# A change to a kernel

A Trainium2 kernel in raw Bass. Each change is traced through the code before it is run; then its result is given, and at the end why.

## The inputs

From the reference program:

~~~python
kernel_name = 'mk_macaron_d1_jaxref_r4_24a286'
~~~

The reference program's inputs, by name, type and shape:

~~~text
L0_attn_x: float32 [2, 2048, 256]
L0_attn_Wq: float32 [256, 256]
L0_attn_bq: float32 [256]
L0_attn_Wk: float32 [256, 256]
L0_attn_bk: float32 [256]
L0_attn_Wv: float32 [256, 256]
L0_attn_bv: float32 [256]
L0_attn_Wo: float32 [256, 256]
L0_attn_bo: float32 [256]
L0_ffn_gate_w: float32 [16, 256]
L0_ffn_Wg: float32 [16, 512, 256]
L0_ffn_Wu: float32 [16, 512, 256]
L0_ffn_Wd: float32 [16, 256, 512]
L0_ffn_Ws_g: float32 [512, 256]
L0_ffn_Ws_u: float32 [512, 256]
L0_ffn_Ws_d: float32 [256, 512]
~~~

## The kernel

This version passes the check below. Parts that the changes do not touch are left out, as marked.

~~~python
from contextlib import ExitStack
import numpy as np
B, S, D = 2, 2048, 256
N = B * S
P = 128
NT = N // P
TPB = S // P
NQ = NT // 4
E, F = 16, 512
CAP = S * 2 // E
H, HD = 16, 16
VW = HD + 1
DC = D // P
FC = F // P
ROW = D + E
WQ = 16
EPS = 1e-5
# ... lines 18 to 23 stand in the diff
        self.sem, self.by, self.base, self.total = sem, by, 0, 0
    def part(self, ins, amount):
        ins.then_inc(self.sem, amount)
        self.total += amount
    def done(self, ins):
        self.part(ins, self.by)
# ... lines 30 to 32 left out
    def at(self, n):
        return self.sem, self.base + n * self.by
    def wait(self, eng, n):
        if n > 0:
            eng.wait_ge(*self.at(n))
class Steps:
    def __init__(self, sem, names):
        self.sem, self.names, self.K = sem, names, len(names)
        self.at = {n: k for k, n in enumerate(names)}
# ... lines 42 to 46 left out
    def wait(self, eng, name, i, d=0):
        v = self.value(name, i, d)
        if isinstance(v, int) and v <= 0:
            return
        eng.wait_ge(self.sem, v)
    def done(self, ins, name):
        assert self.names[self.next] == name, (self.names[self.next], name)
        self.next = (self.next + 1) % self.K
        ins.then_inc(self.sem, 1)
    def skip(self, eng, i, names):
        first = self.at[names[0]]
# ... lines 58 to 71 left out
class Program:
    def __init__(self, nc, ins, out):
        import concourse.bass as bass
        from concourse import mybir
        self.nc, self.bass, self.ins, self.out = nc, bass, ins, out
# ... lines 77 to 79 left out
        def dram(name, shape):
            return nc.dram_tensor(name, shape, self.f32, kind="Internal").ap()
        self.x1 = dram("x_after_ffn1", [N, D])
# ... lines 83 to 86 left out
    def counter(self, name, by=1):
        if name not in self.signals:
            self.signals[name] = Signal(self.own.sem(name), by)
        return self.signals[name]
    def region(self, st, name, size):
        at = self.nc.sbuf_base + -self.nc.sbuf_base % 32
        st.sb(name, [P, size // 4])
        assert self.nc.sbuf_base == at + size
        return lambda n_, shape, dt, off=0: self.nc.alloc_sbuf_tensor_at(
            f"{name}_{n_}_{self.nc.next_id()}", shape, dt, offset=at + off)
    def settle(self, eng):
        eng.sem_inc(self.settled, 1)
    def scope(self):
# ... lines 100 to 102 left out
        st.sb = lambda name, shape, dt=self.f32: st.enter_context(nc.sbuf_tensor(tag + name, shape, dt))
        st.ps = lambda name, shape, dt=self.f32: st.enter_context(nc.psum_tensor(tag + name, shape, dt))
# ... lines 105 to 107 left out
    def load_stack(self, eng, dst, a, head, sem):
        tab, ds = self.qk[a], self.bass.ds
        for lo, n in ((0, 2 * HD), (2 * HD, HD)) if a == 0 else ((0, HD), (HD, 2 * HD)):
            eng.dma_start(dst[lo:lo + n, :].bitcast(self.f32), tab[ds(head * (2 * HD), n), :]).then_inc(sem, 16)
    def product3(self, pe, out, w_hi, w_lo, x_hi, x_lo, start, stop):
        pe.matmul(out, w_hi, x_hi, start=start, stop=False)
        pe.matmul(out, w_hi, x_lo, start=False, stop=False)
        return pe.matmul(out, w_lo, x_hi, start=False, stop=stop)
    def load_constants(self, st):
        nc, ALU = self.nc, self.ALU
        self.ident = st.sb("ident", [P, P])
# ... lines 119 to 122 left out
        route = st.sb("route", [P, P + G + 8 + 1 + B * E + P])
# ... lines 124 to 127 left out
        self.pick = route[:, P + G + 9:P + G + 9 + B * E]
        self.same_expert = route[:, P + G + 9 + B * E:]
        self.bits = st.sb("bits", [P, NBITS], self.i32)
        self.powers = st.sb("powers", [P, NBITS])
        self.gate = st.sb("gate", [P, DC, 7 * 2 * E], self.f32r)
        self.eps = st.sb("eps", [P, 1])
        self.tile_of = st.sb("tile_of", [P, TPB, E], self.bf16)
        self.settled = st.sem("settled")
# ... lines 136 to 141 stand in the diff
            @blk.sync
            def _(sp):
                def load_x(q):
                    self.counter(f"x{q}", 16).done(sp.dma_start(self.first_x[:, q, :, :], self.ins["x"].rearrange("(q t p) d -> q p t d", t=4, p=P)[q]))
                load_x(0)
                sp.dma_start(self.ident[:, :], self.ins["c_ident"]).then_inc(s_id, 16)
                sp.dma_start(raw[:, :], self.ins["c_masks"]).then_inc(s_in, 16)
                sp.dma_start(self.bits[:, :], self.ins["c_bits"]).then_inc(s_in, 16)
                sp.dma_start(gate[:, :, :], self.ins["gate_wT"].rearrange("(c p) e -> p c e", p=P)).then_inc(s_gate, 16)
                sp.dma_start(route[:, :], self.ins["c_route"]).then_inc(s_id, 16)
                for q in range(1, EARLY):
# ... lines 153 to 159 left out
            def _(dve):
# ... lines 161 to 164 left out
                for k, m in enumerate((self.tri, self.ones)):
                    dve.tensor_copy(m[:, :], raw[:, k * P:(k + 1) * P])
# ... lines 167 to 169 left out
                at = 3 * 2 * E
                dve.tensor_copy(self.gate[:, :, at:at + E], gate[:, :, :]).then_inc(s_cast, 1)
                dve.wait_ge(s_cast, 2)
# ... lines 173 to 179 stand in the diff
        KN = 6
        with self.scope() as t, nc.Block() as blk:
            KB = 1024
            region = lambda name, size: self.region(t, name, size)
            columns_at = [region(f"columns{h}", 32 * KB) for h in range(2)]
# ... lines 185 to 187 left out
            XT = [columns_at[h]("XT", [P, J, DC, W], f32r) for h in range(2)]
            wts = [weights_at[k]("wts", [P, 6, DC * F], f32r) for k in range(2)]
            xn_all = weights_at[0]("xn", [P, KN, 4, D], f32)
            hT = [hidden_at(f"hT{h}", [P, 2, FC, W], f32r, 16 * KB * h) for h in range(2)]
            assert first == 0 or self.x_at == hidden_base
            xq_all = hidden_at("xq", [P, J, 4, D], f32)
            raw = [t.sb("raw_g", [P, DC, F]), t.sb("raw_u", [P, DC, F]), t.sb("raw_d", [P, FC, D])]
            gl, hf = t.sb("gl", [P, 2, W]), t.sb("hf", [P, 2, W])
            eo = t.sb("eo", [P, 2, 4, D])
            xr = t.sb("xr", [P, 2, 4, ROW])
            wt = t.sb("wt", [P, 2, 4])
# ... lines 199 to 202 left out
            std, rstd, shift = (t.sb(n_, [P, 2, 4]) for n_ in ("std", "rstd", "shift"))
# ... lines 204 to 207 left out
            pD = t.ps("pD", [P, 2, 2, D])
            pX, pC = t.ps("pX", [P, W]), t.ps("pC", [P, W])
# ... lines 210 to 218 left out
            xq = lambda q: (self.first_x if q < first else xq_all)[:, q, :, :]
            xn = lambda q: xn_all[:, q % KN, :, :]
            def weight(k, w, h):
                return wts[k][:, 2 * w + h, :].rearrange("p (c f) -> p c f", c=FC if w == 2 else DC)
            slot = lambda s: 1 if s < J else s % 2
            column = lambda s: s if s < J else s % 2
            sig = self.counter
            s_x = [sig(f"x{q}", 16) for q in range(J)]
            s_raw = [sig(f"raw{w}", 16) for w in range(3)]
            s_stored = [sig(f"stored{k}", 16) for k in range(KN)]
            s_scores = sig("scores_stored", 16 * 4 * B)
            s_res = [sig(f"res{k}", 16) for k in range(2)]
            s_so = [sig(f"shared_out{k}", 16) for k in range(2)]
            s_rows = [sig(f"gathered{k}", 64) for k in range(2)]
            s_sc = [sig(f"scattered{k}", 64) for k in range(2)]
            s_lg, s_lgT = sig("pe_lg"), sig("act_lgT")
            s_LT, s_L, s_turned, s_T, s_G, s_U, s_D, s_tot, s_rpe = (sig("pe_" + n_) for n_ in
                ("LT", "L", "rows", "T", "G", "U", "D", "tot", "route"))
            s_std, s_xn, s_xh, s_ex, s_gelu, s_hh, s_wh = (sig("act_" + n_) for n_ in
                ("std", "xn", "xh", "ex", "gelu", "hh", "wh"))
            s_st6, s_mv, s_rstd, s_shift, s_xl, s_soft, s_rowed, s_mul, s_hl, s_ev, s_wl, s_wt, s_dif, s_cnt, s_v, s_go, s_hot, s_idx = (
# ... lines 240 to 245 stand in the diff
            G = P // WQ
            NG = E // G
            FAR, ROUND = 4096.0, float(3 << 22)
            diag = t.sb("diag", [P, B * E])
            thr, need = t.sb("thr", [P, B, E]), t.sb("need", [P, B, E])
            gt, eq, sel = (t.sb(n_, [P, B, TPB, E], bf16) for n_ in ("gt", "eq", "sel"))
            hi, lo = t.sb("hi", [P, B * TE], bf16), t.sb("lo", [P, B * TE], bf16)
# ... lines 253 to 256 left out
            fits = spare[:, 1, 0:B * TE].rearrange("p (b t e) -> p b t e", b=B, e=E)
# ... lines 258 to 379 left out
            tv, xv, ov = quads(self.table[:, 0:D]), quads(x), quads(out)
# ... lines 381 to 387 left out
            def _(sp):
                def load_x(q):
                    s_x[q].done(sp.dma_start(xq(q), xv[q]))
                def load_weight(e, w):
                    s_wl.wait(sp, 3 * (e - 1) + w + 1)
# ... lines 393 to 404 left out
                for w in range(3):
                    s_wls.wait(sp, w + 1)
                    s_raw[w].done(sp.dma_start(raw[w][:, :, :], expert_src[w][0]))
                with nc.allow_non_contiguous_dma(reason="64-byte rows"):
                    for b in range(B):
                        for j in range(4):
                            s_scores.part(sp.dma_start(self.table[:, D:ROW].rearrange("(b j t p) e -> b j p t e", b=B, t=4, p=P)[b][j],
# ... lines 412 to 415 left out
                    load_weight(1, w)
                for d in range(4, J):
                    load_residual(d)
# ... lines 419 to 424 stand in the diff
                    t_.wait_ge(*s_xn.at(q + 1))
                    s_xh.wait(t_, 2 * (q - 1))
                    s_xl.wait(t_, 2 * (q - 1))
                    for j in range(4):
                        for c in range(DC):
                            m = t_.transpose(pT(q, c)[:, j * P:(j + 1) * P], xn(q)[:, j, c * P:(c + 1) * P], self.ident[:, :])
                    s_LT.done(m)
                def logits(q):
                    t_.wait_ge(*s_xl.at(2 * (q + 1)))
                    b, r = q // 4, q % 4
                    for c in range(DC):
                        for h in range(2):
                            m = t_.matmul(pL(b), self.gate[:, c, (3 - r) * 2 * E:(3 - r) * 2 * E + P], XT[h][:, q, c, :],
                                          start=(r, c, h) == (0, 0, 0), stop=(r, c, h) == (3, DC - 1, 1))
# ... lines 439 to 444 left out
                def side(s, h):
                    if h == "l":
                        turn_logits(1)
                    if (s, h) in search:
                        s_cnt.wait(t_, search[s, h] + 1)
                        s_tot.done(t_.matmul(pC[:, 0:1], self.same_expert[:, :], cnt[:, :], start=True, stop=True))
                    for step in route_pe.get((s, h), []):
                        step(t_)
                def gu(s, f, hook={}):
                    i = s - 1
                    n, k, col = 4 * i + f, slot(i), column(i)
                    if f == 0:
# ... lines 457 to 459 left out
                        else:
                            s_wl.wait(t_, 3 * (i - J) + 2)
                    for w, (ps, user, by) in enumerate(((pG, s_gelu, s_G), (pU, s_mul, s_U))):
                        user.wait(t_, n - 1)
                        for c in range(DC):
                            cols = slice(f * P, (f + 1) * P)
                            m = self.product3(t_, ps(f % 2), weight(k, w, 0)[:, c, cols], weight(k, w, 1)[:, c, cols],
                                              XT[0][:, col, c, :], XT[1][:, col, c, :], c == 0, c == DC - 1)
                            if c == DC - 1:
# ... lines 469 to 501 stand in the diff
                    if item > J:
                        s_xl.wait(t_, 2 * (item - 1) + c + 1)
                    for q in range(4):
                        m = t_.transpose(turned(c)[:, q * P:(q + 1) * P], xr[:, item % 2, q, c * P:(c + 1) * P], self.ident[:, :])
                    s_T.done(m)
# ... lines 507 to 513 left out
                for s in range(1, J + 1):
                    gu(s, 0, {(0, 1): "a"} if s > 1 else {(0, 0): "l"})
                    gu(s, 1, {(0, 1): "b"} if s > 1 else {})
                    if s == 1:
                        t_.wait_ge(*s_soft.at(B))
                        for j in range(4):
                            m = t_.transpose(pX[:, j * P:(j + 1) * P], scores[:, j, :, :, :].rearrange("p b t e -> p (b t e)"),
                                             self.ident[:, :])
# ... lines 522 to 531 left out
                turn(J, 0)
                turn(J, 1)
                for s in range(J + 1, NI + 2):
                    if s <= NI:
                        gu(s, 0)
                        gu(s, 1)
# ... lines 538 to 544 stand in the diff
                        gu(s, 2)
                        gu(s, 3)
            @blk.scalar
            def _(a):
                def deviation(q):
                    a.wait_ge(*s_mv.at(q + 1))
                    s_rstd.wait(a, q - 1)
                    s_std.done(a.activation(std[:, q % 2, :], mv[:, q % 2, :, 1], ACT.Sqrt, bias=self.eps[:, :]))
                def normalize(q):
# ... lines 554 to 557 left out
                    for j in range(4):
                        m = a.activation(xn(q)[:, j, :], xq(q)[:, j, :], ACT.Identity, bias=shift[:, q % 2, j:j + 1],
                                         scale=rstd[:, q % 2, j:j + 1])
                    s_xn.done(m)
                def columns(q):
                    a.wait_ge(*s_LT.at(q + 1))
                    for c in range(DC):
                        s_xh.done(a.activation(XT[0][:, q, c, :], pT(q, c), ACT.Copy))
                def gathered(item):
                    s_U.wait(a, 4 * (item - 1))
                    for c in range(DC):
                        s_T.wait(a, 2 * (item - J) + c + 1)
# ... lines 570 to 578 left out
                def hidden(s, f):
# ... lines 580 to 585 left out
                    if f == 0:
                        s_D.wait(a, 2 * (i - 1))
                    s_hh.done(a.activation(hT[0][:, i % 2, f, :], hf[:, f % 2, :], ACT.Copy))
                def split(item, w):
                    s_raw[w].wait(a, item - J + 2)
# ... lines 591 to 594 left out
                    elif w < 2:
                        s_U.wait(a, 4 * (item - 1))
                    else:
                        s_D.wait(a, 2 * (item - 1))
# ... lines 599 to 615 left out
                a.wait_ge(*s_xn.at(J))
# ... lines 617 to 632 left out
            def _(v):
                def statistics(q):
                    v.wait_ge(*s_x[q].at(1))
# ... lines 636 to 640 left out
                    s_std.wait(v, q - 1)
# ... lines 642 to 646 left out
                def scale(q):
                    v.wait_ge(*s_std.at(q + 1))
                    s_xn.wait(v, q - 1)
# ... lines 650 to 653 left out
                def low_columns(q):
                    for c in range(DC):
                        v.wait_ge(*s_xh.at(2 * q + c + 1))
# ... lines 657 to 679 left out
                def side(s, h):
                    n = search.get((s, h))
                    if n is not None:
                        if n == 0:
                            link(v, v.tensor_copy(cand[:, :], self.bits[:, 0:1]))
                        else:
                            decide(n - 1)
                        s_cnt.done(v.tensor_scalar(ge[:, :], rows[:, :, :].rearrange("p j k -> p (j k)"), cand[:, :].bitcast(f32),
                                                   None, ALU.is_ge, ALU.add, accum_out=cnt[:, :]))
                        if n + 1 < NBITS:
                            link(v, v.tensor_tensor(either[:, :], cand[:, :], self.bits[:, n + 1:n + 2], ALU.bitwise_or))
                    elif hooks.index((s, h)) == NBITS if (s, h) in hooks else False:
                        decide(NBITS - 1)
                    for step in route_dve.get((s, h), []):
                        step(v)
                def mul(s, f):
# ... lines 696 to 699 left out
                    s_hl.wait(v, n - 1)
# ... lines 701 to 705 left out
                def gathered(item):
                    for c in range(DC):
                        v.wait_ge(*s_xh.at(2 * item + c + 1))
                        s_xl.done(v.tensor_tensor(XT[1][:, column(item), c, :], turned(c),
                                                  XT[0][:, column(item), c, :].bitcast(f32), ALU.subtract))
                def evacuate(s, h):
                    d = s - 2
                    k = d % 2
                    if h == 0:
                        if d < J:
                            v.wait_ge(*s_res[k].at(d // 2 + 1))
                        else:
                            s_so[k].wait(v, J // 2)
                            s_sc[k].wait(v, (d - J) // 2)
                            s_wt.wait(v, d - J + 1)
                    v.wait_ge(*s_D.at(2 * d + h + 1))
                    for r in range(2):
                        q = 2 * h + r
                        if d < J:
                            m = v.scalar_tensor_tensor(eo[:, k, q, :], pD[:, h, r, :], 0.5, eo[:, k, q, :], ALU.mult, ALU.add)
# ... lines 726 to 731 stand in the diff
                    s_wt.done(v.tensor_copy(wt[:, item % 2, :].unsqueeze(1), col))
                def split(item, w):
                    s_wh.wait(v, 3 * (item - J + 1) + w + 1)
                    split_lo(v, slot(item), w, s_wl)
# ... lines 736 to 779 left out
                side(J + 1, "a")
# ... lines 781 to 787 left out
                for s in range(J + 1, NI + 2):
                    if s < NI:
                        split(s, 0)
                    if s <= NI:
                        mul(s, 0)
                        mul(s, 1)
                        low(s, 0)
                        low(s, 1)
# ... lines 796 to 802 stand in the diff
                        gate_weights(s)
                        split(s, 2)
                    if s <= NI:
# ... lines 806 to 810 left out
            def _(g):
                def gather(item):
                    k, e = item % 2, item - J
                    if e >= 2:
                        s_T.wait(g, 2 * (e - 1))
                        s_wt.wait(g, e - 1)
                    self.settle(g)
                    rows_ = idx[:, e, :, :].rearrange("p b h -> p (b h)")
                    for q in range(4):
                        s_rows[k].part(g.indirect_dma_start(xr[:, k, q, :], None, self.table[:, :],
                                                            bass.IndirectOffsetOnAxis(rows_[:, q:q + 1], 0)), 16)
                def scatter(item):
                    k, e = item % 2, item - J
                    if e == 0:
                        for n_ in range(2):
                            s_so[n_].wait(g, J // 2)
# ... lines 827 to 834 stand in the diff
                                                          None, compute_op=ALU.add), 16)
                for q in range(J):
                    g.wait_ge(*s_xn.at(q + 1))
                    if q >= KN:
                        s_stored[q % KN].wait(g, 1)
                    s_stored[q % KN].done(g.dma_start(tv[q], xn(q)))
                    if 3 <= q <= 5:
                        s_wh.wait(g, q - 2)
                        split_lo(g, 1, q - 3, s_wls)
                for d in range(J):
                    g.wait_ge(*s_ev.at(2 * (d + 1)))
                    s_so[d % 2].done(g.dma_start(ov[d], eo[:, d % 2, :, :]))
# ... lines 847 to 852 left out
                        gather(J + 1)
                for s in range(J + 1, NI + 2):
                    if J + 1 < s + 1 < NI and s > J:
# ... lines 856 to 863 stand in the diff
        nc, ALU, ACT, bass, AX = self.nc, self.ALU, self.ACT, self.bass, self.AX
        f32, f32r, bf16, sig = self.f32, self.f32r, self.bf16, self.counter
# ... lines 866 to 872 stand in the diff
            xq = t.sb("xq", [P, 3, 4, D])
            xn = t.sb("xn", [P, 2, 4, D])
            st6, mv = t.sb("st6", [P, 2, 4, 6]), t.sb("mv", [P, 2, 4, 2])
            std, rstd, shift = (t.sb(n_, [P, 2, 4]) for n_ in ("std", "rstd", "shift"))
            xT = [self.sk_at(f"xT{h}", [P, 2, DC, W], f32r, (16 + 8 * h) * 1024) for h in range(2)]
            turn_pair = self.sq_at("turns", [P, 2, 4, W], f32, 16 * 1024)
            turn_last = self.rows_at("turns", [P, 4, W], f32, 24 * 1024)
            turns = [turn_pair[:, 0, :, :], turn_pair[:, 1, :, :], turn_last[:, :, :]]
            half = [self.rows_at(f"half{h}", [P, KS, 2, W], f32r, 12 * 1024 * h) for h in range(2)]
            squares = t.sb("squares", [P, 4, W], bf16)
# ... lines 883 to 885 left out
            pX = t.ps("pX", [P, DC, W])
            pQ = t.ps("pQ", [P, 3, W])
            pV = t.ps("pV", [P, 2, 2, D])
# ... lines 889 to 899 stand in the diff
            def _(sp):
                def load(q):
                    s_xn.wait(sp, q - 2)
                    s_x[q % 3].done(sp.dma_start(xq[:, q % 3, :, :], xv[q]))
                def store(n):
                    q, a_ = n // 2, n % 2
                    sp.wait_ge(*s_lo.at(n + 1))
                    bb, cc = q // (J // B), q % (J // B)
                    for part in range(2):
                        for u in range(2):
# ... lines 910 to 922 stand in the diff
                for q in range(J):
                    if q + 3 < J:
                        load(q + 3)
# ... lines 926 to 932 left out
            def _(t_):
                def turn(q):
                    t_.wait_ge(*s_xn.at(q + 1))
                    for c in range(DC):
                        s_xl.wait(t_, 2 * (q - 1) + c + 1)
                        for j in range(4):
                            m = t_.transpose(pX[:, c, j * P:(j + 1) * P], xn[:, q % 2, j, c * P:(c + 1) * P], self.ident[:, :])
                        s_T.done(m)
                def rows(n):
                    q, k = n // 4, n % 4
                    t_.wait_ge(*s_xl.at(2 * (q + 1)))
                    t_.wait_ge(*s_wl.at(1))
                    s_sq.wait(t_, n - 2)
                    for c in range(DC):
                        cols = slice(k * P, (k + 1) * P)
                        m = self.product3(t_, pQ[:, n % 3, :], w[0][:, c, cols], w[1][:, c, cols],
                                          xT[0][:, q % 2, c, :], xT[1][:, q % 2, c, :], c == 0, c == DC - 1)
                    s_Q.done(m)
                def values(q):
                    for r in range(2):
                        s_ve.wait(t_, 2 * (q - 1) + r + 1)
                        for j in range(2):
                            tok = slice((2 * r + j) * P, (2 * r + j + 1) * P)
                            for c in range(DC):
                                m = self.product3(t_, pV[:, r, j, :], xT[0][:, q % 2, c, tok], xT[1][:, q % 2, c, tok],
                                                  w[0][:, c, 2 * D:], w[1][:, c, 2 * D:], c == 0, c == DC - 1)
                        s_V.done(m)
                def norms(q):
                    t_.wait_ge(*s_sq.at(4 * (q + 1)))
                    s_norm.wait(t_, q // 2)
                    for a_ in range(2):
                        at = 64 * a_ + 32 * (q % 2)
# ... lines 965 to 971 stand in the diff
                    if q >= 1:
                        norms(q - 1)
                    rows(4 * q + 1)
                    if q + 1 < J:
                        turn(q + 1)
# ... lines 977 to 981 left out
                s_tt.done(t_.transpose(pN[0:1, 0:P], top[:, :], self.ident[:, :]))
            @blk.scalar
            def _(a):
                def deviation(q):
                    a.wait_ge(*s_mv.at(q + 1))
                    s_rstd.wait(a, q - 1)
                    s_std.done(a.activation(std[:, q % 2, :], mv[:, q % 2, :, 1], ACT.Sqrt, bias=self.eps[:, :]))
                def normalize(q):
                    a.wait_ge(*s_shift.at(q + 1))
                    s_T.wait(a, 2 * (q - 1))
# ... lines 992 to 997 stand in the diff
                    for c in range(DC):
                        a.wait_ge(*s_T.at(2 * q + c + 1))
                        s_xh.done(a.activation(xT[0][:, q % 2, c, :], pX[:, c, :], ACT.Copy))
# ... lines 1001 to 1007 stand in the diff
                    self.s_rows[n % KS].wait(a, n // KS)
                    s_hi.done(a.activation(half[0][:, n % KS, :, :], turns[n % 3][:, 0:2, :], ACT.Copy))
                def value(q):
                    for r in range(2):
                        a.wait_ge(*s_V.at(2 * q + r + 1))
                        dst = self.vres[:, 4 * q + 2 * r:4 * q + 2 * r + 2, 0:H * VW].rearrange("p t (h w) -> p t h w", w=VW)
                        a.wait_ge(*s_clear.at(2))
                        for j in range(2):
# ... lines 1016 to 1027 stand in the diff
                    if q >= 1:
                        high(2 * q - 1)
                    if q + 2 < J:
                        deviation(q + 2)
                    if q + 1 < J:
                        columns(q + 1)
# ... lines 1034 to 1036 left out
                    if q + 2 < J:
                        normalize(q + 2)
                    value(q)
                high(2 * J - 1)
# ... lines 1041 to 1049 stand in the diff
                    s_std.wait(v, q - 1)
                    s_shift.wait(v, q - 1)
                    self.settle(v)
                    for j in range(4):
                        m = v.bn_aggr(mv[:, q % 2, j, :], st6[:, q % 2, j, :])
                    s_mv.done(m)
                def scale(q):
                    v.wait_ge(*s_std.at(q + 1))
                    s_xn.wait(v, q - 1)
                    s_rstd.done(v.reciprocal(rstd[:, q % 2, :], std[:, q % 2, :]))
                    v.wait_ge(*s_rstd.at(q + 1))
                    s_shift.done(v.scalar_tensor_tensor(shift[:, q % 2, :], mv[:, q % 2, :, 0], -1.0, rstd[:, q % 2, :],
                                                        ALU.mult, ALU.mult))
                def low_columns(q):
                    for c in range(DC):
                        v.wait_ge(*s_xh.at(2 * q + c + 1))
                        s_xl.done(v.tensor_tensor(xT[1][:, q % 2, c, :], pX[:, c, :], xT[0][:, q % 2, c, :].bitcast(f32), ALU.subtract))
# ... lines 1067 to 1073 stand in the diff
                        m = v.scalar_tensor_tensor(turns[k][:, to, :], pQ[:, n % 3, :], bias[:, n % 4:n % 4 + 1],
                                                   trig[:, cs, at:at + W], ALU.add, ALU.mult)
                    s_turn.done(m)
                def largest(q):
# ... lines 1078 to 1081 left out
                with nc.allow_low_precision(reason="zeros and ones"):
                    s_set.done(v.tensor_reduce(head_of[:, 0:H], self.ident[:, :].rearrange("p (h w) -> p h w", w=HD // 2), AX.X, ALU.add))
# ... lines 1084 to 1107 left out
                s_flag.done(v.tensor_tensor(prod[:, :], best[:, 0:1], best[:, 1:2], ALU.mult))
# ... lines 1109 to 1111 left out
            @blk.gpsimd
            def _(g):
                s_clear.done(g.memset(zero[:, :], 0.0))
# ... lines 1115 to 1120 stand in the diff
                def turned(n):
                    k = n % 3
                    g.wait_ge(*s_turn.at(2 * (n + 1)))
                    g.tensor_tensor(turns[k][:, 0, :], turns[k][:, 0, :], turns[k][:, 2, :], ALU.subtract)
                    s_y.done(g.tensor_tensor(turns[k][:, 1, :], turns[k][:, 1, :], turns[k][:, 3, :], ALU.add))
                def low(n):
                    g.wait_ge(*s_hi.at(n + 1))
                    s_lo.done(g.tensor_tensor(half[1][:, n % KS, :, :], turns[n % 3][:, 0:2, :],
                                              half[0][:, n % KS, :, :].bitcast(f32), ALU.subtract))
                for n in range(2 * J):
                    turned(n)
# ... lines 1132 to 1137 stand in the diff
        OFF = S - P
        with self.scope() as t, nc.Block() as blk:
            qa, ka = t.sb("qa", [KR, S], self.f32r), t.sb("ka", [KR, S], self.f32r)
            qc = t.sb("qc", [KR, P], self.f32r)
            mask = t.sb("mask", [P, OFF + S], self.bf16)
            ident = t.sb("ident", [P, P], self.bf16)
            mx = t.sb("mx", [P, TPB])
            halves = t.sb("halves", [TPB, 2, P], self.f32r)
            pS = t.ps("pS", [P, S])
# ... lines 1147 to 1149 left out
            dve_h = t.steps("dve_head", ["hi", "lo"])
            pe_h = t.steps("pe_head", ["turned"])
            s_ld, s_st, s_go = t.sem("load"), t.sem("store"), t.sem("go")
            s_mask, s_ident = t.sem("mask"), t.sem("ident")
# ... lines 1154 to 1162 left out
            def _(sp):
                def run(sp):
                    for n in range(3):
                        self.s_rows[n].wait(sp, (2 * NQ - n + 2) // 3)
                    def head(h):
# ... lines 1168 to 1170 left out
                        dve_h.wait(sp, "lo", h)
# ... lines 1172 to 1177 left out
            def _(g):
                def run(g):
                    g.memset(mask[:, :], 0.0).then_inc(s_mask, 1)
                    g.wait_ge(s_mask, 1)
                    g.affine_select(out=mask[:, :], in_=mask[:, :], compare_op=ALU.is_ge, fill=NEG, base=OFF,
                                    pattern=[[-1, OFF + S]], channel_multiplier=1).then_inc(s_mask, 1)
                guarded(g, run)
            @blk.vector
            def _(v):
                def run(v):
                    v.tensor_copy(ident[:, :], self.ident[:, :]).then_inc(s_ident, 1)
                    v.sem_inc(s_go, 1)
                    def head(h):
# ... lines 1191 to 1201 left out
                        dve_h.done(v.tensor_scalar(halves[:, 0, :], pM[:, 0:P], -1.0, None, ALU.mult), "hi")
                        dve_h.wait(v, "hi", h)
# ... lines 1204 to 1239 left out
        k, pair, at = g % 2, hh // 2, 64 * (hh % 2) + 3 * HD
        head = g * 4 + hh
        self.s_ld[k][pair].part(sp.dma_start(self.sq[at:at + 2, k, pair, :].bitcast(self.f32), self.shift[head]), 16)
    def attention(self, x, out):
        nc, ALU, ACT, bass = self.nc, self.ALU, self.ACT, self.bass
        f32, f32r, sig = self.f32, self.f32r, self.counter
# ... lines 1246 to 1250 left out
        RING = 3
        with self.scope() as t, nc.Block() as blk:
            sq, sk, vres = self.sq, self.sk, self.vres
# ... lines 1254 to 1263 left out
            raw = turned_at("raw", [P, DC, D], f32)
# ... lines 1265 to 1300 left out
            first = {j: min(n for n, i_ in enumerate(items) if i_[0] == j) for j in range(len(blocks))}
# ... lines 1302 to 1306 left out
            slot, piece_at, split_at = [], {}, {}
            spent, w, free = 0, 0, 0
            while len(slot) < len(items):
# ... lines 1310 to 1322 left out
                waits = len(slot) < len(items) and known[len(slot)] <= w
# ... lines 1324 to 1342 left out
            s_w, s_b = sig("attn_w", 16), sig("attn_bias", 16)
# ... lines 1344 to 1349 left out
            s_copy, s_rs, s_y, s_yq, s_free, s_yT, s_wh, s_xb = (sig("attn_dve_" + n_) for n_ in
# ... lines 1351 to 1392 left out
            def _(t_):
# ... lines 1394 to 1403 left out
                def scores(u):
                    kind, a_, b_ = units[u]
                    s_exp.wait(t_, u - RING + 1)
                    to = pS[:, u % RING, :, :]
# ... lines 1408 to 1444 left out
                def project(m_, c, r):
                    t_.wait_ge(*s_wh.at(2))
                    k, n_ = split_no[m_, c], place[m_, c, r]
                    t_.wait_ge(*s_yT.at(2 * k + 2 + 2 * (k == len(quads) - 1 and r)))
                    if (m_, c, r) in late:
                        t_.wait_ge(*s_exp.at(NU))
                        to = at_end(m_, c, r)
                    else:
                        s_free.wait(t_, n_)
                        to = pT[:, :]
# ... lines 1455 to 1474 left out
            def _(a):
                for u, (kind, a_, b_) in enumerate(units):
                    a.wait_ge(*s_S.at(u + 1))
                    if kind == "pair":
# ... lines 1479 to 1482 left out
                        to = pr[:, at:at + 2, :]
                    else:
                        if a_ >= 2:
                            s_O.wait(a, max(item_no[a_ - 2, "cut", c] for c in ((1, 3), (1, 3), (2,))[b_]) + 1)
                        to = prs[:, a_ % 2, 2 * b_:2 * b_ + 2, :]
# ... lines 1488 to 1503 left out
            def _(v):
                blocks_of = lambda a_: a_.rearrange("p (k d) -> p k d", d=2 * HD)
                flat = lambda a_: a_.rearrange("p k d -> p (k d)")
                def turn(j, part=slice(0, 512)):
                    v.wait_ge(*s_O.at(final[j] + 1))
                    s_y.wait(v, j)
                    s_copy.done(v.transpose(tO[:, part], pO[:, part]))
# ... lines 1511 to 1524 left out
                def split(m, c, part=slice(0, 512), again=0):
# ... lines 1526 to 1529 left out
                    v.wait_ge(*s_y.at(last_of(m, c) + 1 + again))
# ... lines 1531 to 1549 left out
                for n in range(NW):
                    if n == 60:
                        v.wait_ge(*s_w.at(1))
                        s_wh.done(v.tensor_copy(wo[0][:, :, :], raw[:, :, :]))
                        v.wait_ge(*s_wh.at(1))
# ... lines 1555 to 1576 left out
    def attn(self, x, out):
        sig = self.counter
        with self.scope() as st:
            self.unsafe = st.sb("unsafe", [1, 1], self.i32)
            self.sq_at, self.sk_at = (self.region(st, n_, 32 * 1024) for n_ in ("sq", "sk"))
            self.sq = self.sq_at("rows", [P, 2, 2, S], self.f32r)
            self.sk = self.sk_at("rows", [P, 2, 2, S], self.f32r)
            self.s_clear = sig("pool_clear")
            self.vres = st.sb("vres", [P, NT, H * VW + 16])
            self.rows_at = self.region(st, "rows", 32 * 1024)
            self.s_rows = [sig(f"rows_stored{k}", 64) for k in range(3)]
            self.s_ld = [[sig(f"loaded{k}{pair}", 16 * 10) for pair in range(2)] for k in range(2)]
            self.projections(st, x)
            self.exact_shift()
            self.attention(x, out)
def build(nc, ins, out):
    prog = Program(nc, ins, out)
# ... lines 1594 to 1600 stand in the diff
    a = {k: np.asarray(v) for k, v in inputs.items()}
    p = np.arange(P)
    same = (p[:, None] % E == p[None, :] % E) & (p[:, None] // (P // B) == p[None, :] // (P // B))
    masks = np.concatenate([p[:, None] <= p[None, :], np.ones((P, P))], 1).astype(np.float32)
    be = np.arange(B * E)
    pick = p[:, None] == ((be // E) * (P // B) + be % E)[None, :]
# ... lines 1607 to 1609 left out
    ang = (np.arange(1, S + 1, dtype=np.float32)[:, None] * theta[None, :]).astype(np.float64)
    rope = np.stack([np.cos(ang), np.sin(ang)]).astype(np.float32)
    HF = HD // 2
    by_half = lambda w: w.reshape(H, 2, HF, -1).transpose(1, 0, 2, 3).reshape(D, -1)
    t = lambda w: np.ascontiguousarray(w.T)
    te = lambda w: np.ascontiguousarray(np.transpose(w, (0, 2, 1)))
    return {
# ... lines 1617 to 1629 left out
        "c_rope": np.ascontiguousarray(np.tile(rope.transpose(2, 0, 1), (H, 1, 1))),
    }
def kernel(**inputs):
# ... lines 1633 to 1637 left out
    ins = {n: nc.dram_tensor(n, a.shape, mybir.dt.from_np(a.dtype), kind="ExternalInput").ap()
# ... lines 1639 to 1643 left out
~~~

## The check

Each version is built for the chip and then run in the instruction-level simulator with its race detector on. The run must end, and the outputs must be finite and agree with the reference within bounds. A version can fail by a data race, a semaphore race, a deadlock, NaN or inf, wrong values, a read of memory that it has not written, or a refusal by the build. The simulator fills memory that was never written with NaN and refuses most reads of bytes that still belong to an earlier tile.

## Change 1, to the kernel above

~~~diff
--- before.py
+++ after.py
@@ -18,6 +18,7 @@
 SAFE_NORMS = 14000.0
 XQ_AT = 112 * 1024
 EARLY = 2
+QKV_AT = 216 * 1024
 NBITS = 30
 class Signal:
     def __init__(self, sem, by):
@@ -136,6 +137,7 @@
         at = nc.sbuf_base + -nc.sbuf_base % 32 + XQ_AT
         self.first_x = nc.alloc_sbuf_tensor_at("first_x", [P, EARLY, 4, D], self.f32, offset=at)
         self.x_at = at
+        self.qkv_raw = nc.alloc_sbuf_tensor_at("qkv_raw", [P, DC, 3 * D], self.f32, offset=QKV_AT)
         with self.scope() as t, nc.Block() as blk:
             raw, gate = t.sb("raw", [P, 2 * P]), t.sb("gate_raw", [P, DC, E])
             s_in, s_id, s_gate, s_cast = t.sem("in"), t.sem("ident"), t.sem("gate_in"), t.sem("cast")
@@ -173,7 +175,7 @@
                 dve.tensor_tensor(self.gate[:, :, at + E:at + 2 * E], gate[:, :, :], self.gate[:, :, at:at + E].bitcast(self.f32),
                                   ALU.subtract).then_inc(s_cast, 1)
                 dve.wait_ge(s_cast, 3)
-    def ffn(self, x, out, first=0):
+    def ffn(self, x, out, first=0, following=None):
         nc, ALU, ACT, AX, bass = self.nc, self.ALU, self.ACT, self.AX, self.bass
         f32, f32r, bf16 = self.f32, self.f32r, self.bf16
         J, NI, W = NQ, NQ + E, 4 * P
@@ -240,6 +242,8 @@
                 sig("dve_" + n_) for n_ in ("stats", "mv", "rstd", "shift", "xl", "soft", "rows", "mul", "hl", "ev", "wl", "wt",
                                             "dif", "cnt", "route", "go", "hot", "idx"))
             s_wls = sig("pool_wl")
+            s_Dq, s_evq = sig("pe_last_D"), sig("dve_last_ev")
+            BY_BANK = (0, 2, 1, 3)
             hooks = [(1, h) for h in "cfg"] + [(s, h) for s in range(2, J + 1) for h in "abcdefg"]
             search = {at: n for n, at in enumerate(hooks[:NBITS])}
             TE = TPB * E
@@ -419,6 +423,10 @@
                 for e in range(2, E):
                     for w in range(3):
                         load_weight(e, w)
+                if following:
+                    following(sp)
+                for k in range(2):
+                    s_sc[k].wait(sp, E // 2)
             @blk.tensor
             def _(t_):
                 def turn_x(q):
@@ -469,33 +477,41 @@
                                 by.done(m)
                             if (w, c) in hook:
                                 side(s, hook[w, c])
+                def rows_down(d, q, c):
+                    k = slot(d)
+                    rows_ = slice(q * P, (q + 1) * P)
+                    return self.product3(t_, pD[:, q // 2, q % 2, :], hT[0][:, d % 2, c, rows_], hT[1][:, d % 2, c, rows_],
+                                         weight(k, 2, 0)[:, c, :], weight(k, 2, 1)[:, c, :], c == 0, c == FC - 1)
                 def down(s, h, hook={}):
                     d = s - 2
-                    k = slot(d)
-                    last = d == NI - 1
-                    early = [(q, c) for q in (0, 2) for c in range(FC - 1)] if last else []
                     if h == 0:
-                        t_.wait_ge(*s_hl.at(4 * d + (FC - 1 if last else FC)))
+                        t_.wait_ge(*s_hl.at(4 * (d + 1)))
                         if d < J:
                             t_.wait_ge(*s_wls.at(3))
                         else:
                             s_wl.wait(t_, 3 * (d - J) + 3)
                         if d == 0:
                             t_.wait_ge(*s_soft.at(B))
-                    s_ev.wait(t_, 2 * (d - 1) + (2 if last else h + 1))
-                    order = [(q, c) for q in (2 * h, 2 * h + 1) for c in range(FC) if (q, c) not in early]
-                    if h == 0:
-                        order = early + order
-                    for q, c in order:
-                        if last and (q, c) == (0, FC - 1):
-                            t_.wait_ge(*s_hl.at(4 * (d + 1)))
-                        rows_ = slice(q * P, (q + 1) * P)
-                        m = self.product3(t_, pD[:, q // 2, q % 2, :], hT[0][:, d % 2, c, rows_], hT[1][:, d % 2, c, rows_],
-                                          weight(k, 2, 0)[:, c, :], weight(k, 2, 1)[:, c, :], c == 0, c == FC - 1)
-                        if (q, c) == (2 * h + 1, FC - 1):
-                            s_D.done(m)
-                        if (q, c) in hook:
-                            side(s, hook[q, c])
+                    s_ev.wait(t_, 2 * (d - 1) + h + 1)
+                    for q in (2 * h, 2 * h + 1):
+                        for c in range(FC):
+                            m = rows_down(d, q, c)
+                            if (q, c) == (2 * h + 1, FC - 1):
+                                s_D.done(m)
+                            if (q, c) in hook:
+                                side(s, hook[q, c])
+                def last_down(d):
+                    t_.wait_ge(*s_hl.at(4 * d + FC - 1))
+                    s_wl.wait(t_, 3 * (d - J) + 3)
+                    s_ev.wait(t_, 2 * d)
+                    for q in BY_BANK[:2]:
+                        for c in range(FC - 1):
+                            rows_down(d, q, c)
+                    t_.wait_ge(*s_hl.at(4 * (d + 1)))
+                    for q in BY_BANK:
+                        for c in range(FC - 1 if q in BY_BANK[:2] else 0, FC):
+                            m = rows_down(d, q, c)
+                        s_Dq.done(m)
                 def turn(item, c):
                     if c == 0:
                         s_rows[item % 2].wait(t_, (item - J) // 2 + 1)
@@ -538,7 +554,9 @@
                     if s < NI:
                         turn(s, 0)
                         turn(s, 1)
-                    if s > J + 1:
+                    if s > NI:
+                        last_down(NI - 1)
+                    elif s > J + 1:
                         down(s, 0)
                         down(s, 1)
                     if s <= NI:
@@ -726,6 +744,14 @@
                         else:
                             m = v.tensor_scalar(eo[:, k, q, :], pD[:, h, r, :], wt[:, k, q:q + 1], 0.5, ALU.mult, ALU.mult)
                     s_ev.done(m)
+                def evacuate_last(d):
+                    k = d % 2
+                    s_sc[k].wait(v, (d - J) // 2)
+                    s_wt.wait(v, d - J + 1)
+                    for n, q in enumerate(BY_BANK):
+                        v.wait_ge(*s_Dq.at(n + 1))
+                        s_evq.done(v.tensor_scalar(eo[:, k, q, :], pD[:, q // 2, q % 2, :], wt[:, k, q:q + 1], 0.5,
+                                                   ALU.mult, ALU.mult))
                 def gate_weights(item):
                     s_ev.wait(v, 2 * (item - 1))
                     col = xr[:, item % 2, :, :].rearrange("p q w -> p w q")[:, D + item - J:D + item - J + 1, :]
@@ -796,7 +822,9 @@
                     if s < NI:
                         gathered(s)
                         split(s, 1)
-                    if s > J + 1:
+                    if s > NI:
+                        evacuate_last(NI - 1)
+                    elif s > J + 1:
                         evacuate(s, 0)
                         evacuate(s, 1)
                     if s < NI:
@@ -827,8 +855,11 @@
                     else:
                         s_sc[1 - k].wait(g, (e - 1) // 2 + 1)
                     rows_ = idx[:, e, :, :].rearrange("p b h -> p (b h)")
-                    for q in range(4):
-                        if q % 2 == 0:
+                    for n, q in enumerate(BY_BANK if item == NI - 1 else range(4)):
+                        if item == NI - 1:
+                            g.wait_ge(*s_evq.at(n + 1))
+                            self.settle(g)
+                        elif q % 2 == 0:
                             g.wait_ge(*s_ev.at(2 * item + q // 2 + 1))
                             self.settle(g)
                         s_sc[k].part(g.indirect_dma_start(out, bass.IndirectOffsetOnAxis(rows_[:, q:q + 1], 0), eo[:, k, q, :],
@@ -856,8 +887,6 @@
                         gather(s + 1)
                     if s > J + 1:
                         scatter(s - 2)
-                for k in range(2):
-                    s_sc[k].wait(g, E // 2)
         for made in self.signals.values():
             made.base = made.total
     def projections(self, st, x):
@@ -866,7 +895,7 @@
         J, W, KS = NQ, 4 * P, 3
         with self.scope() as t, nc.Block() as blk:
             w = [t.sb(f"w{h}", [P, DC, 3 * D], f32r) for h in range(2)]
-            raw = t.sb("raw", [P, DC, 3 * D])
+            raw = self.qkv_raw
             trig = t.sb("trig", [P, 2, S])
             bias = t.sb("bias", [P, 4])
             head_of = t.sb("head_of", [P, 32], bf16)
@@ -889,11 +918,13 @@
             pN = t.ps("pN", [P, W])
             s_x = [sig(f"proj_x{k}", 16) for k in range(3)]
             s_w, s_c, s_zero = sig("proj_w", 16), sig("proj_const", 16), sig("proj_zero", 16)
+            s_x0, s_n0 = sig("proj_x_first", 16), sig("proj_act_first")
+            s_trig = [sig(f"proj_trig{k}", 16) for k in range(S // W)]
             s_T, s_Q, s_V, s_N, s_tt = (sig("proj_pe_" + n_) for n_ in ("T", "Q", "V", "N", "top"))
-            s_wh, s_std, s_xn, s_xh, s_sq, s_hi, s_ve = (sig("proj_act_" + n_) for n_ in ("wh", "std", "xn", "xh", "sq", "hi", "v"))
+            s_std, s_xn, s_xh, s_sq, s_hi, s_ve = (sig("proj_act_" + n_) for n_ in ("std", "xn", "xh", "sq", "hi", "v"))
             s_set, s_st6, s_mv, s_rstd, s_shift, s_xl, s_turn, s_norm, s_top, s_flag = (
                 sig("proj_dve_" + n_) for n_ in ("set", "stats", "mv", "rstd", "shift", "xl", "turn", "norm", "top", "flag"))
-            s_wl, s_y, s_lo = (sig("proj_pool_" + n_) for n_ in ("wl", "y", "lo"))
+            s_wh, s_wl, s_y, s_lo = (sig("proj_pool_" + n_) for n_ in ("wh", "wl", "y", "lo"))
             s_clear = self.s_clear
             xv = x.rearrange("(q t p) d -> q p t d", t=4, p=P)
             @blk.sync
@@ -910,13 +941,14 @@
                             dst = self.qk[a_].rearrange("(b h r u f) s -> b r u h f s", b=B, r=2, u=2, f=HD // 2)[bb][part][u]
                             self.s_rows[n % KS].part(sp.dma_start(dst[:, :, cc * W:(cc + 1) * W],
                                                                   half[part][:, n % KS, u, :].bitcast(f32)), 16)
-                load(0)
-                s_w.done(sp.dma_start(raw[:, :, 0:2 * D], self.ins["WqkT"].rearrange("(c p) f -> p c f", p=P)))
-                s_w.done(sp.dma_start(raw[:, :, 2 * D:], self.ins["WvT"].rearrange("(c p) f -> p c f", p=P)))
-                load(1)
+                for j in range(4):
+                    s_x0.done(sp.dma_start(xq[:, 0, j, :], xv[0][:, j, :]))
                 s_c.done(sp.dma_start(bias[:, :], self.ins["b_rows"]))
-                s_c.done(sp.dma_start(trig[:, :, :], self.ins["c_rope"]))
-                load(2)
+                for k in range(S // W):
+                    if k < 2:
+                        load(k + 1)
+                    part = slice(k * W, (k + 1) * W)
+                    s_trig[k].done(sp.dma_start(trig[:, :, part], self.ins["c_rope"][:, :, part]))
                 sp.wait_ge(*s_clear.at(1))
                 s_zero.done(sp.dma_start(self.shift.rearrange("h c (k s) -> h (c k) s", s=512),
                                          zero[:, :].unsqueeze(1).to_broadcast([B * H, 2 * S // 512, 512])))
@@ -965,7 +997,12 @@
                         for u in range(2):
                             m = t_.matmul(pN[at:at + 32, :], head_of[:, :], squares[:, 2 * a_ + u, :], start=u == 0, stop=u == 1)
                     s_N.done(m)
-                turn(0)
+                for j in range(4):
+                    t_.wait_ge(*(s_n0.at(j + 1) if j < 3 else s_xn.at(1)))
+                    for c in range(DC):
+                        m = t_.transpose(pX[:, c, j * P:(j + 1) * P], xn[:, 0, j, c * P:(c + 1) * P], self.ident[:, :])
+                        if j == 3:
+                            s_T.done(m)
                 t_.wait_ge(*s_set.at(2))
                 for q in range(J):
                     rows(4 * q)
@@ -992,6 +1029,8 @@
                     for j in range(4):
                         m = a.activation(xn[:, q % 2, j, :], xq[:, q % 3, j, :], ACT.Identity, bias=shift[:, q % 2, j:j + 1],
                                          scale=rstd[:, q % 2, j:j + 1])
+                        if q == 0 and j < 3:
+                            s_n0.done(m)
                     s_xn.done(m)
                 def columns(q):
                     s_V.wait(a, 2 * (q - 1))
@@ -1001,7 +1040,7 @@
                 def square(n):
                     a.wait_ge(*s_turn.at(n + 1))
                     s_N.wait(a, n // 4)
-                    a.wait_ge(*s_c.at(2))
+                    a.wait_ge(*s_c.at(1))
                     s_sq.done(a.activation(squares[:, n % 4, :], pQ[:, n % 3, :], ACT.Square, bias=bias[:, n % 4:n % 4 + 1]))
                 def high(n):
                     a.wait_ge(*s_y.at(n + 1))
@@ -1016,12 +1055,10 @@
                             m = a.activation(dst[:, j, :, 0:HD], pV[:, r, j, :].rearrange("p (h w) -> p h w", w=HD), ACT.Copy)
                         s_ve.done(m)
                 deviation(0)
-                a.wait_ge(*s_w.at(2))
-                s_wh.done(a.activation(w[0][:, :, :], raw[:, :, :], ACT.Copy))
                 normalize(0)
                 deviation(1)
+                columns(0)
                 normalize(1)
-                columns(0)
                 for q in range(J):
                     square(4 * q)
                     square(4 * q + 1)
@@ -1041,9 +1078,12 @@
             @blk.vector
             def _(v):
                 def statistics(q):
-                    s_x[q % 3].wait(v, q // 3 + 1)
+                    if q > 0:
+                        s_x[q % 3].wait(v, q // 3 + (q % 3 > 0))
                     s_mv.wait(v, q - 1)
                     for j in range(4):
+                        if q == 0:
+                            v.wait_ge(*s_x0.at(j + 1))
                         m = v.bn_stats(st6[:, q % 2, j, :], xq[:, q % 3, j, :])
                     s_st6.done(m)
                     v.wait_ge(*s_st6.at(q + 1))
@@ -1067,7 +1107,9 @@
                 def rotate(n):
                     q, u, k = n // 4, n % 2, n // 2 % 3
                     v.wait_ge(*s_Q.at(n + 1))
-                    v.wait_ge(*s_c.at(2))
+                    v.wait_ge(*s_c.at(1))
+                    if n < 4 * (S // W):
+                        v.wait_ge(*s_trig[q].at(1))
                     s_lo.wait(v, n // 2 - 2)
                     at = (q % (J // B)) * W
                     for to, cs in ((u, 0), (3 - u, 1)):
@@ -1115,6 +1157,8 @@
                 g.memset(self.vres[:, :, H * VW:], 0.0)
                 heads = self.vres[:, :, 0:H * VW].rearrange("p t (h w) -> p t h w", w=VW)
                 s_clear.done(g.memset(heads[:, :, :, HD:HD + 1], 1.0))
+                g.wait_ge(*s_w.at(0))
+                s_wh.done(g.tensor_copy(w[0][:, :, :], raw[:, :, :]))
                 g.wait_ge(*s_wh.at(1))
                 s_wl.done(g.tensor_tensor(w[1][:, :, :], raw[:, :, :], w[0][:, :, :].bitcast(f32), ALU.subtract))
                 s_clear.done(g.memset(self.sk[:, 0, :, :].bitcast(f32), 1.0))
@@ -1132,6 +1176,10 @@
                     if n >= 1:
                         low(n - 1)
                 low(2 * J - 1)
+    def load_projection_weights(self, sp):
+        s_w = self.counter("proj_w", 16)
+        s_w.done(sp.dma_start(self.qkv_raw[:, :, 0:2 * D], self.ins["WqkT"].rearrange("(c p) f -> p c f", p=P)))
+        s_w.done(sp.dma_start(self.qkv_raw[:, :, 2 * D:], self.ins["WvT"].rearrange("(c p) f -> p c f", p=P)))
     def exact_shift(self):
         nc, ALU, ACT, bass, AX = self.nc, self.ALU, self.ACT, self.bass, self.AX
         KR, NEG = 3 * HD, -1e30
@@ -1594,7 +1642,7 @@
     with prog.scope() as st:
         prog.own, prog.signals = st, {}
         prog.load_constants(st)
-        prog.ffn(ins["x"], prog.x1, first=EARLY)
+        prog.ffn(ins["x"], prog.x1, first=EARLY, following=prog.load_projection_weights)
         prog.attn(prog.x1, prog.x2)
         prog.ffn(prog.x2, out)
 def layout(inputs):
~~~

### Trace

1. The hunks, in order.
 - `QKV_AT = 216 * 1024`, and `qkv_raw` `[P, DC, 3*D]` f32 at that absolute offset.
 - `ffn` gains `following`. New signals `s_Dq`, `s_evq`; new order `BY_BANK = (0, 2, 1, 3)`.
 - sync: `following(sp)`, then the `s_sc[k]` tail waits, moved from gpsimd.
 - tensor: `rows_down`, a simpler `down`, and `last_down` for item NI-1 on the two `pD` banks.
 - vector: `evacuate_last`. gpsimd: last scatter by quarter on `s_evq`.
 - projections: `raw` becomes `qkv_raw`; new `s_x0`, `s_n0`, `s_trig[0..3]`; `s_wh` moves to Pool; x tile 0 is loaded in four DMAs; `trig` in four; first turn per `j`; `columns(0)` before `normalize(1)`.
 - vector waits: `s_x0` per `j`, `s_x` counts shifted, `s_trig[q]`.
 - `load_projection_weights` issues two DMAs on `proj_w`.

2. Space. `qkv_raw` is 2*768*4 = 6144 bytes, ending at 222 KiB, under the 224 KiB that are active. Is it in the 16 KiB DMA-descriptor carveout? The printed lines do not show whether `nc.sbuf_base` starts above the carveout or the carveout is on top. The full scope sums include left-out lines as well, so no refusal can be shown here.

3. Weights semaphore. `load_projection_weights` adds 32 to `proj_w` while `ffn` is traced, and the tail sets `made.base = made.total`, so base = 32. `g.wait_ge(*s_w.at(0))` is therefore a wait for 32, the full count of both DMAs. The early load is covered. `s_wh` is then done once by Pool and awaited by `g.wait_ge(*s_wh.at(1))` before the subtraction. Both tensors are in SBUF, which Pool may access. PE waits `s_wl.at(1)`, which follows `s_wh`.

4. Moved tail waits. J = 8, NI = 24, E = 16. Each `s_sc[k]` receives 8 items of 64. `s_sc[k].wait(sp, E // 2)` asks for 8*64 = 512 above base, the exact total. sync now holds the end of the block for the scatters, as gpsimd did.

5. Counts after the last item leaves `s_D` and `s_ev`. Both now stop at 46. Visible later waits ask for at most 2*(23-1) = 44 in `hidden`, `split` and `gate_weights`, and `last_down` asks `s_ev` for 2*23 = 46. No visible wait asks for 48. `evacuate_last(23)` has k = 1 and waits `s_sc[1]` for 7 items, e = 1, 3, ..., 13, which exist. `s_so[1]` was already awaited by the vector engine at d = 9. The scatter reads quarter q after `s_evq` n+1 in the same order. No deadlock.

6. `last_down` accumulation. `pD[:, q // 2, q % 2, :]` puts q = 0, 1 in one 2 KiB bank and q = 2, 3 in the other. Early work opens q = 0 and q = 2, one group per bank. Each receives c = 3 before q = 1 or q = 3 issues `start`, which clears the bits of the whole bank. The closed groups keep their data, so the sums are right.

7. Does the vector engine read a bank that PE then writes? After q = 0, `s_Dq` is 1 and `evacuate_last` reads bank 0. PE proceeds to q = 2, c = 3 (three matmuls, bank 1), then q = 1 into bank 0. No `s_evq` wait stands in `last_down`. Reading q = 0 and writing q = 1 are thus unordered in one bank on all quadrants. The columns differ, but the Trainium skill's PSUM page says a different address in the same bank and quadrant still collides. The same holds for q = 2 against q = 3. The former code signalled only per full bank. This is a real hazard. Whether it shows depends on time overlap or on the checker ordering by bank: three 256-column matmuls and signalling precede the write, against one 256-column PSUM read.

8. First x tile in projections. sync runs four times `s_x0.done(sp.dma_start(xq[:, 0, j, :], ...))`, each adding 16 to the one semaphore `proj_x_first`, with no wait between. Is each intermediate wait tied to its DMA? The vector engine waits for 16, 32, 48, 64 and after each runs `bn_stats` on `xq[:, 0, j, :]`. The source and destination both have 128 partitions outermost, so each DMA is spread over 16 engines, each posting +1. With four in flight, 16 can be reached by, say, 12 increments of DMA 0 and 4 of DMA 1. The Trainium skill's DMA page states exactly this: completion is not FIFO per issuing engine, and a shared semaphore can pass before the earlier DMA has fully landed. Only the wait for 64 is sound. The waits at 16, 32 and 48 can be met by different increments, and `bn_stats` may read bytes not yet landed. No other line closes it: `s_mv.wait(v, -1)` is a no-op.

9. Contrast with the neighbours: `s_x` has three semaphores for three slots, `s_res` two, and the new `s_trig` has one for each part. `s_x0` alone has intermediate waits on DMAs in flight.

10. Shifted counts of `s_x`. Slot 0 gets load(3), its first: q = 3 waits 1 + 0 = 1. Slot 1: q = 1 waits 0 + 1 = 1, q = 4 waits 2. Slot 2: q = 2 waits 1, q = 5 waits 2. q = 6 waits 2 on slot 0. All right. `load(3)` waits for `s_xn` 1, after ACT's reads of slot 0.

11. `s_trig[q]` for n < 16 gives q = 0..3, one signal each. Later q reuse parts already awaited. `s_c` now has one DMA, and waits ask for 1.

12. First turn. `s_n0` 1..3 then `s_xn.at(1)` match four activations in order. `s_T` gets 2 at j = 3, one for each bank. `columns(0)` needs those and not `normalize(1)`; `deviation(1)` precedes it. No visible cycle.

13. Weighing. Two places remain: the unordered bank use in step 7, run earlier in time but dependent on how bank overlap is judged, and the shared `s_x0` of step 8, whose intermediate waits are ambiguous on every schedule. The second is the firmer. The forecast is a semaphore race on `proj_x_first`, with the `pD` bank conflict as the chief alternative.

Verdict before the run: it fails with a semaphore race (chance of passing: 13 in 100).

### Result

The version failed with a data race.

~~~text
PsumBankConflict: PSUM bank conflict (core 0): DVE READ(111_pD) and the earlier PE WRITE(111_pD) both use PSUM bank 4, partitions 0-31, and nothing orders them: the earlier instruction is PE instruction #2672 and engine DVE is only synchronized with PE instructions through #2657.
Prior Instruction I-3387 :  PE Matmult out=[dt.float32@111_pD_set+256:[[1024, 128], [1, 256]]] in=[dt.float32r@weights1_wts_119_120_set+4864:[[6144, 128], [1, 256]], dt.float32r@hidden_hT1_125_126_set+3712:[[4096, 128], [1, 128]]] start_tensor_calc=False stop_tensor_calc=True tile_size=(128, 128) tile_position=(0, 0)  update:S[49_pe_last_D]++1
Current Instruction I-5878 : DVE TensorScalarPtr wait:S[49_pe_last_D]>=1 out=[dt.float32@111_eo_set+1024:[[2048, 128], [1, 256]]] in=[dt.float32@111_pD_set:[[1024, 128], [1, 256]], dt.float32@111_wt_set+4:[[8, 128], [1, 1]], 0.5] op0=AluOpType.mult reverse0=False op1=AluOpType.mult reverse1=False apply_transpose=False is_tensor_scalar_addr=False is_scalar_tensor_tensor=False is_tensor_tensor_scan=False negate_second_output=False  update:S[49_dve_last_ev]++1
~~~

## Trying a fix

Step 7 found this: #2672 is the last matmul of q = 1, 3 + 12 after #2657, and DVE reads q = 0 of bank 4 knowing only `pe_last_D` 1. PE must await `s_evq` before q = 1 and q = 3. Step 8's shared `s_x0` needs splitting too.

~~~diff
--- before.py
+++ after.py
@@ -509,5 +509,6 @@
                             rows_down(d, q, c)
                     t_.wait_ge(*s_hl.at(4 * (d + 1)))
-                    for q in BY_BANK:
+                    for n, q in enumerate(BY_BANK):
+                        s_evq.wait(t_, n - 1)
                         for c in range(FC - 1 if q in BY_BANK[:2] else 0, FC):
                             m = rows_down(d, q, c)
@@ -919,5 +920,5 @@
             s_x = [sig(f"proj_x{k}", 16) for k in range(3)]
             s_w, s_c, s_zero = sig("proj_w", 16), sig("proj_const", 16), sig("proj_zero", 16)
-            s_x0, s_n0 = sig("proj_x_first", 16), sig("proj_act_first")
+            s_x0, s_n0 = [sig(f"proj_x_first{j}", 16) for j in range(4)], sig("proj_act_first")
             s_trig = [sig(f"proj_trig{k}", 16) for k in range(S // W)]
             s_T, s_Q, s_V, s_N, s_tt = (sig("proj_pe_" + n_) for n_ in ("T", "Q", "V", "N", "top"))
@@ -943,5 +944,5 @@
                                                                   half[part][:, n % KS, u, :].bitcast(f32)), 16)
                 for j in range(4):
-                    s_x0.done(sp.dma_start(xq[:, 0, j, :], xv[0][:, j, :]))
+                    s_x0[j].done(sp.dma_start(xq[:, 0, j, :], xv[0][:, j, :]))
                 s_c.done(sp.dma_start(bias[:, :], self.ins["b_rows"]))
                 for k in range(S // W):
@@ -1084,5 +1085,5 @@
                     for j in range(4):
                         if q == 0:
-                            v.wait_ge(*s_x0.at(j + 1))
+                            v.wait_ge(*s_x0[j].at(1))
                         m = v.bn_stats(st6[:, q % 2, j, :], xq[:, q % 3, j, :])
                     s_st6.done(m)
~~~

PE now writes q = 1 after one evacuation and q = 3 after two; the evacuations awaited need from `last_down` only `s_Dq` 1 and 2, already signalled, so no cycle arises. Each quarter of the first x tile has its own semaphore, so a wait for 16 counts one DMA only. Three more semaphores are needed, and the total in use is not printed. Faults in the later projections, which this stop may have hidden, are the main remaining risk. Chance of passing: 83 in 100.

The patched version passed the check.

The run confirms that the bank conflict is gone. The patch cures it: PE writes q = 1 and q = 3 only after the other quarter of that bank has been read. It gives up the overlap of those reads with matmuls into the same bank. Splitting `s_x0` was not tested alone, so the pass proves no fault there; the patched version was not run on a chip.

## Why change 1 failed

The rule stands in the message and on the Trainium skill's PSUM page: two engines on one bank and quadrant must be ordered, even at different columns. Before the change, `s_D.done(m)` came only at `(q, c) == (2 * h + 1, FC - 1)`, after both quarters of a bank. That page measured a matmul write against a VectorE read as a hardware error, so on a chip the run can end with an error and the read can return wrong data when the two overlap.

The trace in hindsight. Step 7 found the real pair, but it added "Whether it shows depends on time overlap or on the checker ordering by bank". The PSUM page asks for a guard by bank and quadrant, and no printed wait orders q = 0's read against q = 1's write, so the conflict needed no timing argument.

Step 13 then ranked `s_x0` first because its waits are "ambiguous on every schedule". It noted that the bank use is "run earlier in time" but gave that too little weight: `prog.ffn(ins["x"], ...)` runs before `prog.attn`, which calls `projections`. The forecast of a semaphore race on `proj_x_first` was therefore wrong: the run stopped at the `pD` conflict.

Step 8's account of `s_x0` holds. Increments of a later DMA on other engines are ordered neither after the wait nor after the increments it counted, so the intermediate waits race. No run shows the checker's verdict on it. The patched version does not have it, since `s_x0` became four semaphores, each awaited with `s_x0[j].at(1)`.

To carry over. When a change hands over PSUM results in pieces smaller than a bank, check that every other engine's access to the same bank and quadrant is ordered against the read, whatever the columns. When two faults are found, mend both; to forecast which one the run reports, see which phase of the program runs first.
